# A change to a kernel

A Trainium2 kernel in raw Bass. Each change is traced through the code before it is run; then its result is given, and at the end why.

## The inputs

The reference program's inputs, by name, type and shape:

~~~text
L0_attn_x_bld: float32 [2, 1024, 128]
L0_attn_Wq: float32 [128, 16, 64]
L0_attn_Wkv_down: float32 [128, 32]
L0_attn_Wk_up: float32 [32, 16, 64]
L0_attn_Wv_up: float32 [32, 16, 64]
L0_attn_Wout: float32 [16, 64, 128]
L0_ffn_base_W: float32 [128, 128]
L0_ffn_base_b: float32 [128]
L0_ffn_shared_A: float32 [16, 128]
L0_ffn_shared_B: float32 [128, 16]
L0_ffn_routed_A: float32 [6, 16, 128]
L0_ffn_routed_B: float32 [6, 128, 16]
L0_ffn_router_W: float32 [6, 128]
L0_ffn_router_b: float32 [6]
L0_c: float32 [2, 128]
L0_wmod: float32 [128, 768]
L1_attn_in_proj_w: float32 [384, 128]
L1_attn_in_proj_b: float32 [384]
L1_attn_out_w: float32 [128, 128]
L1_attn_out_b: float32 [128]
L1_ffn_norm_w: float32 [128]
L1_ffn_w_macro: float32 [4, 128]
L1_ffn_w_micro: float32 [4, 2, 128]
L1_ffn_w1: float32 [8, 256, 128]
L1_ffn_w2: float32 [8, 128, 256]
L1_c: float32 [2, 128]
L1_wmod: float32 [128, 768]
~~~

## The kernel

This version passes the check below. Parts that the changes do not touch are left out, as marked.

~~~python
from contextlib import ExitStack
import numpy as np
import concourse.bass as bass
from concourse import mybir
F32 = mybir.dt.float32
F16 = mybir.dt.float16
BF16 = mybir.dt.bfloat16
ALU = mybir.AluOpType
ACT = mybir.ActivationFunctionType
AX = mybir.AxisListType
P = 128
B, L, D = 2, 1024, 128
T = B * L
NT = T // P
CH = 512
NC = T // CH
H0, C0, HD0 = 16, 32, 64
GR = 4
NG = B * H0 // GR
QB = L // P
# ... lines 21 to 26 stand in the diff
SUB = len(SEGS)
DIAG = [k for k, (c, kb, q0) in enumerate(SEGS) if kb >= 4 * c]
PAIRS = SUB // 2
LAG, SUM_LAG = 2, 5
VALUES_FIRST = (1, 5)
BURSTS = [[(4, 0)], [(5, 0)], [(6, 0)], [(0, 0), (2, 0)], [(3, 0)], [(7, 0)], [(1, 0), (5, 1)], [(7, 1)],
          [(4, 1), (6, 1)]]
NB = len(BURSTS)
assert sorted(u for b in BURSTS for u in b) == [(i, h) for i in range(QB) for h in range(1 + (i >= 4))]
PRE, EXTRA = NB + 1, ((1, 1), (3, 1))
# ... lines 37 to 40 left out
def columns(m):
    at = 0
    for i, half in BURSTS[m % NB]:
# ... lines 44 to 46 left out
def burst_table():
# ... lines 48 to 53 left out
    assert m == NB * NG
# ... lines 55 to 63 left out
Q_LOTS = [(0, 1), (1, 2), (2, GR), (GR, NG)]
# ... lines 65 to 70 left out
OUT_AT = [UNITS - 14, UNITS - 12, UNITS - 6]
ROUTE_AT = [5, 6, 8, 9, 10]
LAST_STAGE = 5
LATER_Q = [(n // 2, n % 2) for n in range(2, 2 * NG)]
# ... lines 75 to 81 stand in the diff
            return ctx.enter_context(nc.sbuf_tensor(name, shape, dt))
        def sem(name):
            return ctx.enter_context(nc.semaphore(name))
        bank = [ctx.enter_context(nc.psum_tensor(f"bank{i}", [P, CH], F32)) for i in range(2)]
        stT = ctx.enter_context(nc.psum_tensor("stT", [P, 2, 2 * CH], F32))
        bankY = ctx.enter_context(nc.psum_tensor("bankY", [P, CH], F32))
        bankM = ctx.enter_context(nc.psum_tensor("bankM", [P, CH], F32))
        quad = [stT[:, i // 2, (i % 2) * CH:(i % 2 + 1) * CH] for i in range(4)]
        heads_max = stT[:].rearrange("p a (b t) -> p (a b) t", t=CH)
        identf = sb("identf", [P, P])
# ... lines 92 to 97 stand in the diff
        xc = sb("xc", [P, T])
        sq = sb("sq", [P, T])
        rstd = sb("rstd", [P, T])
        hT = sb("hT", [P, T])
        cT = sb("cT", [P, 2, B])
        csil = sb("csil", [P, 3, 2 * B])
        wmod = sb("wmod", [P, 2, 6 * D])
        mod = sb("mod", [P, 2, 6, B])
        sgn = sb("sgn", [P, 2, 2, B])
        E0, R0 = 6, 16
        NR = R0 * (E0 + 1)
        bwT = sb("bwT", [P, D])
        downT = sb("downT", [P, NR])
        up = sb("up", [NR, D])
# ... lines 112 to 115 left out
        wqkv = sb("wqkv", [P, 3 * D])
# ... lines 117 to 129 left out
        def sa(name, shape, dt=F32):
            return attn.enter_context(nc.sbuf_tensor(name, shape, dt))
        wq_wo = sa("wq_wo", [P, H0, D])
        wk_wv = sa("wk_wv", [P, H0, C0])
        wqT, wo = wq_wo[0:HD0], wq_wo[HD0:P]
        wkT, wvT = wk_wv[0:HD0], wk_wv[HD0:P]
        wkv = sa("wkv", [P, GR, C0])
        qk = sa("qk", [P, H0 * C0])
        vo = sa("vo", [P, H0 // GR, D])
        lat_hi = sa("lat_hi", [P, T], F16)
        lat = sa("lat", [97, T], F16)
        latO = sa("latO", [P, NT, C0])
# ... lines 142 to 165 left out
        wts = sb("wts", [P, NT, 8])
        wx = sb("wx", [P, NT, NR])
# ... lines 168 to 181 left out
        w1h = sb("w1h", [P, 2, E1 * F1], F16)
        w2h = sb("w2h", [P, 2, E1 * F1], F16)
        xnh = sb("xnh", [P, 2, T], F16)
        cT16 = sb("cT16", [104, T], F16)
# ... lines 186 to 193 stand in the diff
            "pool_passed", "proj_done", "x_updated", "out_turned", "out_rows", "stored")}
        x_loaded = [sem(f"x_loaded{c}") for c in range(NC)]
        q_placed = [sem(f"q_placed{i}") for i in range(len(Q_LOTS))]
        N = {n: sem("n_" + n) for n in ("mean", "centred", "squared", "var", "ln", "rstd", "scaled", "h")}
# ... lines 198 to 209 left out
        x_dram = a["x"].rearrange("b (n p) d -> p (b n) d", p=P)
        out_dram = out.rearrange("b (n p) d -> p (b n) d", p=P)
        block = ctx.enter_context(nc.Block())
# ... lines 213 to 219 stand in the diff
        def need(eng, s, v):
            if not isinstance(v, int) or v > 0:
                eng.wait_ge(s, v)
        def windows(eng, body):
            def slot(j):
                body(j, lambda d: (j - d, (j - d) % 2) if 0 <= j - d < NT else None)
            for j in range(6):
                slot(j)
            with eng.Fori(3, NT // 2) as n:
                for p in range(2):
                    body(2 * n + p, lambda d: (2 * n + p - d, (p + d) % 2))
            for j in range(NT, NT + LAST_STAGE):
# ... lines 232 to 235 left out
                return [((b + 1) * L - SHIFT, b * L, SHIFT), (b * L, b * L + SHIFT, CH - SHIFT)]
            return [(b * L + at - SHIFT, b * L + at, CH)]
        def need_low(eng, u):
# ... lines 239 to 245 stand in the diff
            eng.wait_ge(S["sums_ready"], 2 * pp + 2)
        def y_slot_free(eng, g, c):
            if g >= 3:
                eng.wait_ge(S["proj_done"], projected(g - 3, c) + 1)
        def sum_pieces(pp, hs):
            a, b = probs_of(2 * pp)[:, hs], probs_of(2 * pp + 1)[:, hs]
            qa, qb = SEGS[2 * pp % SUB][2], SEGS[(2 * pp + 1) % SUB][2]
            return a[:, :, qb - qa:CH - qa], b[:, :, 0:CH - qb]
        h2_count = sum(len(shifted_pieces(c)) for c in range(NC))
        kT = sq
        oT = rstd
        z = hT
        @block.sync
        def _(sp):
            for c in range(NC):
                sp.dma_start(x_rows[:, 4 * c:4 * c + 4, :], x_dram[:, 4 * c:4 * c + 4, :]).then_inc(x_loaded[c], 16)
                if c == 0:
# ... lines 263 to 276 stand in the diff
            sp.dma_start(rb[:], a["rb"].partition_broadcast(P)).then_inc(W["small_loaded"], 16)
            def place_queries(lot):
                g0, g1 = Q_LOTS[lot]
                sp.wait_ge(S["q_hi_ready"], 2 * g1)
                sp.wait_ge(*((S["q_lo_later"], 2 * g1 - 2) if lot else (S["q_lo_ready"], 2)))
                bq, g2, g3 = g0 // GR, g0 % GR, g0 % GR + g1 - g0
                for j in range(GR):
                    for row, src in ((0, q_hi), (C0, q_lo), (2 * C0, q_hi)):
                        sp.dma_start(q_st[row:row + C0, GR * g0 + j:GR * g1:GR, :],
                                     src[bq][C0 * j:C0 * j + C0, g2:g3, :]).then_inc(q_placed[lot], 16)
            place_queries(0)
            place_queries(1)
            for g in range(NG):
                sp.wait_ge(S["neg_max_ready"], g + 1)
                sp.dma_start(q_st[96:97, GR * g:GR * g + GR, :].rearrange("o j (i t) -> o (j i) t", t=P),
# ... lines 292 to 294 left out
            sp.wait_ge(S["x_updated"], NG)
            sp.dma_start(w1[:], a["w1"]).then_inc(W["w12_loaded"], 16)
            sp.dma_start(w2[:], a["w2"]).then_inc(W["w12_loaded"], 16)
            for c in range(NC):
                sp.wait_ge(S["out_rows"], c + 1)
                sp.dma_start(out_dram[:, 4 * c:4 * c + 4, :], x_rows[:, 4 * c:4 * c + 4, :]).then_inc(S["stored"], 16)
            sp.wait_ge(S["stored"], 16 * NC)
        @block.gpsimd
        def _(pool):
            pool.memset(identf[:], 0.0).then_inc(S["ident_step"], 1)
# ... lines 305 to 310 stand in the diff
            pool.memset(maskb[:], 0.0).then_inc(S["consts"], 1)
            pool.memset(identb[:], 0.0).then_inc(S["consts"], 1)
            pool.wait_ge(S["consts"], 2)
            pool.affine_select(out=identb[:], in_=identb[:], compare_op=ALU.not_equal, fill=1.0, base=0,
                               pattern=[[-1, P]], channel_multiplier=1).then_inc(S["consts"], 1)
            pool.affine_select(out=maskb[:], in_=maskb[:], compare_op=ALU.is_ge, fill=NEG, base=0,
                               pattern=[[-1, P]], channel_multiplier=1).then_inc(S["consts"], 1)
            pool.wait_ge(S["consts"], 4)
            pool.memset(lat[96:97, :], 1.0).then_inc(S["consts"], 1)
            pool.wait_ge(S["consts"], 5)
            pool.memset(ones32[:], 1.0).then_inc(S["consts"], 1)
            pool.memset(part_max[:], -3e38).then_inc(S["consts"], 1)
# ... lines 323 to 328 left out
            pool.affine_select(out=earlier[:], in_=earlier[:], compare_op=ALU.is_ge, fill=0.0, base=-1,
                               pattern=[[1, E0], [-1, E0]], channel_multiplier=0).then_inc(W["pchain"], 1)
            pool.affine_select(out=head_of[:], in_=head_of[:], compare_op=ALU.is_ge, fill=0.0, base=0,
                               pattern=[[-HD1, NH]], channel_multiplier=1).then_inc(W["pchain"], 1)
            pool.affine_select(out=spread[:], in_=spread[:], compare_op=ALU.not_equal, fill=1.0, base=0,
                               pattern=[[-1, E1], [0, P]], channel_multiplier=1).then_inc(W["pchain"], 1)
            pool.affine_select(out=ones_eo[:], in_=ones_eo[:], compare_op=ALU.is_ge, fill=0.0, base=0,
                               pattern=[[-WIN, 2], [0, HD1]], channel_multiplier=1).then_inc(W["pchain"], 1)
            pool.wait_ge(W["pchain"], 9)
            pool.affine_select(out=head_of[:], in_=head_of[:], compare_op=ALU.is_ge, fill=0.0, base=HD1 - 1,
                               pattern=[[HD1, NH]], channel_multiplier=-1).then_inc(W["pchain"], 1)
            pool.affine_select(out=spread[:], in_=spread[:], compare_op=ALU.not_equal, fill=1.0, base=-96,
                               pattern=[[-1, E1], [0, P]], channel_multiplier=1).then_inc(W["pchain"], 1)
            pool.affine_select(out=ones_eo[:], in_=ones_eo[:], compare_op=ALU.is_ge, fill=0.0, base=WIN - 1,
                               pattern=[[WIN, 2], [0, HD1]], channel_multiplier=-1).then_inc(W["pchain"], 1)
# ... lines 344 to 358 left out
            def mask(t):
                for hs in (slice(0, 2), slice(2, 4)):
# ... lines 361 to 363 left out
                    pool.affine_select(out=tri, in_=tri, compare_op=ALU.is_ge, fill=0.0, base=0,
                                       pattern=[[0, 2], [1, P]], channel_multiplier=-1)\
                        .then_inc(S["masked"], 1)
            def add_pair(pp, hs):
                g, p = pp // PAIRS, pp % PAIRS
                pool.wait_ge(S["lat_done"], 2 * pp + 1)
                if 2 * p + 1 in DIAG:
                    pool.wait_ge(S["masked"], 16 * g + 2 * DIAG.index(2 * p + 1) + 2)
                else:
                    pool.wait_ge(S["exp_done"], 8 * pp + 8)
                a, b = sum_pieces(pp, hs)
                pool.tensor_tensor(a, a, b, ALU.add).then_inc(S["sums_ready"], 1)
            for g, c in LATER_Q:
                later_low(g, c)
            for t in range(STEPS + 2):
# ... lines 379 to 382 left out
                pp = (t - 2) // 2
# ... lines 384 to 389 left out
            pool.wait_ge(N["h"], norm_count(2, "h", h2_count))
            pool.wait_ge(W["k_biased"], NC)
            def window(j, stage):
                if stage(2):
# ... lines 394 to 396 left out
                    pool.tensor_copy(hwin[:, q, :], hT[:, bass.ds(i * P, P)]).then_inc(W["hwin_ready"], 1)
                if stage(0):
# ... lines 399 to 402 left out
                    for w in range(2):
                        pool.tensor_tensor(kx[:, q, w],
                                           kT[:, bass.ds(i * P + w * WIN, WIN)].unsqueeze(1).broadcast_to(shape),
                                           head_of[:].unsqueeze(2).broadcast_to(shape), ALU.mult)\
# ... lines 407 to 409 left out
                pool.wait_ge(E["hid_hi"], u + 1)
                pool.tensor_tensor(hidh[:, u % HH, 1, :], hid[:, u % HB, :], hidh[:, u % HH, 0, :], ALU.subtract)\
                    .then_inc(E["hid_lo_odd"], 1)
# ... lines 413 to 431 stand in the diff
                    if c >= 2:
                        pe.wait_ge(N["centred"], norm_count(k, "centred", c - 1))
                    mm(quad[c % 2], mean_w[:], xT[:, c * CH:(c + 1) * CH], start=True, stop=True)\
                        .then_inc(N["mean"], 1)
                def var(c):
                    pe.wait_ge(N["squared"], norm_count(k, "squared", c + 1))
                    if c >= 2:
                        pe.wait_ge(N["ln"], norm_count(k, "ln", c - 1))
                    mm(quad[2 + c % 2], mean_w[:], sq[:, c * CH:(c + 1) * CH], start=True, stop=True)\
                        .then_inc(N["var"], 1)
                for i in range(NC + 1):
                    if i < NC and centre:
# ... lines 444 to 454 stand in the diff
                if c >= 2:
                    pe.wait_ge(S["lat_ready"], c - 1)
                    pe.wait_ge(S["lat_top"], c - 1)
                mm(bank[c % 2][:], wkv[:].rearrange("p r c -> p (r c)"), hT[:, c * CH:(c + 1) * CH],
                   start=True, stop=True).then_inc(S["lat_product"], 1)
            def queries(g, c):
                n = 2 * g + c
                b = g // GR
                if n < 2:
                    pe.wait_ge(N["h"], norm_count(0, "h", c + 1))
# ... lines 465 to 468 left out
                    pe.wait_ge(S["q_staged"], n - 3)
                mm(q_bank(n), qk[:, (g % GR) * P:(g % GR + 1) * P],
                   hT[:, b * L + c * CH:b * L + (c + 1) * CH], start=True, stop=True).then_inc(S["q_product"], 1)
# ... lines 472 to 496 stand in the diff
                parts = list(columns(m))
                diag = [at + width for i, half, at, width in parts if i // 4 == half]
                for i, half, at, width in parts:
                    k0 = bq * L + half * CH
                    for j in range(GR):
                        r = slice(C0 * j, C0 * j + C0)
                        last = mm(quad[j][:, at:at + width], q_hi[bq][r, g % GR, i * P:(i + 1) * P],
                                  lat_hi[r, k0:k0 + width], start=(at == 0), stop=(at + width == CH and not diag))
                for end in diag:
                    for j in range(GR):
                        last = mm(quad[j][:, end - P:end], identb[:], maskb[:], start=False, stop=(end == diag[-1]))
                last.then_inc(S["scores_ready"], 1)
            def turn_max(g):
                pe.wait_ge(S["row_max_ready"], g + 1)
                pe.transpose(quad[2][0:GR * QB, 0:P], row_max[:], identf[:]).then_inc(S["max_turned"], 1)
            def project(n):
                first, c = n // 2 * 2, n % 2
                to = bankM[:] if n < TAIL else quad[c]
# ... lines 515 to 520 left out
            def scores_t(t, part):
# ... lines 522 to 524 left out
                if k == 0 and part == 0:
                    lot = next(i for i, (g0, g1) in enumerate(Q_LOTS) if g0 <= g < g1)
                    pe.wait_ge(q_placed[lot], 16 * 3 * GR)
                    pe.wait_ge(S["max_placed"], 16 * (g + 1))
                for j in (2 * part, 2 * part + 1):
# ... lines 530 to 532 left out
                    mm(bank[e % 2][:, 0:CH - q0], lat[0:97, bq * L + kb * P:bq * L + (kb + 1) * P],
                       q_st[0:97, GR * g + j, c * CH + q0:(c + 1) * CH], start=True, stop=True)\
                        .then_inc(S["st_ready"], 1)
            def values(t):
# ... lines 537 to 545 left out
                for j in range(GR):
                    m = mm(bankY[C0 * j:C0 * j + C0, q0:CH], latO[:, g // GR * QB + kb, :],
                           probs_of(t)[:, j, 0:CH - q0], start=(kb == 0), stop=(kb == 4 * c + 3))
                m.then_inc(S["lat_done"], 1)
            def sums(pp):
                g = pp // PAIRS
                c, kb, q0 = SEGS[2 * pp % SUB]
                v = 2 * g + c
# ... lines 554 to 559 stand in the diff
                    m = mm(bankM[C0 * j:C0 * j + C0, q0:CH], ones32[:], probs_of(2 * pp)[:, j, 0:CH - q0],
                           start=(kb == 0), stop=(kb == 4 * c + 2))
# ... lines 562 to 569 stand in the diff
            pe.wait_ge(S["q_staged"], 2 * NG - 2)
            pe.wait_ge(S["lat_ready"], NC)
            pe.wait_ge(S["latO_ready"], 1)
            pe.wait_ge(S["vo_ready"], 1)
            for t in range(STEPS + SUM_LAG):
                turned, drawn = turn_of(t), project_of(t)
                pp = (t - SUM_LAG) // 2 if t % 2 and t >= SUM_LAG else None
# ... lines 577 to 581 left out
                if first and pp is not None:
                    sums(pp)
# ... lines 584 to 603 left out
            for i in range(NT):
                if i % 4 == 0:
                    pe.wait_ge(N["h"], norm_count(1, "h", i // 4 + 1))
# ... lines 607 to 621 left out
            for c in range(NC):
# ... lines 623 to 626 left out
                mm(outb[c % 2][:], up[:], lowr[:, c % 2, :], start=False, stop=True).then_inc(W["ffn_product"], 1)
                if c + 2 < NC:
                    low(c + 2)
            norm(2, lambda e, c: e.wait_ge(W["x_ffn"], c + 1), True)
# ... lines 631 to 633 left out
            for c in range(NC):
                pe.wait_ge(N["h"], norm_count(2, "h", (3, 3, h2_count, h2_count)[c]))
# ... lines 636 to 697 left out
            def mean(c):
                pe.wait_ge(W["x_att"], (3, 3, 6, 6)[c])
                if c >= 2:
                    pe.wait_ge(N["centred"], norm_count(3, "centred", c - 1))
                mm(quad[c % 2], mean_w[:], xT[:, c * CH:(c + 1) * CH], start=True, stop=True).then_inc(N["mean"], 1)
            def var(k, c):
                pe.wait_ge(N["squared"], norm_count(k, "squared", c + 1))
                if k < 5:
                    pe.wait_ge(N["ln"], norm_count(k, "ln", c + 1) - 2)
# ... lines 707 to 713 left out
                mm(to, mean_w[:], sq[:, c * CH:(c + 1) * CH], start=True, stop=True).then_inc(N["var"], 1)
# ... lines 715 to 747 left out
            def spread_weights(u):
# ... lines 749 to 753 left out
                mm(bankY[:], spread[:, e, :], cT16[:, cs], start=True, stop=True).then_inc(E["cb"], 1)
            def second_product(u):
                q, e = u // E1, u % E1
                need_low(pe, u)
                if e == 0:
                    need(pe, E["z"], q - 1)
                    if q in (3, 5):
                        pe.wait_ge(N["ln"], norm_count(5, "ln", q - 1))
# ... lines 762 to 782 left out
            pe.wait_ge(N["ln"], norm_count(4, "ln", NC))
# ... lines 784 to 788 left out
            for u in range(UNITS):
                k, h, s = next_half(u)
                if s == 1 and k == 1:
                    var(5, 2 * h)
                    var(5, 2 * h + 1)
# ... lines 794 to 803 left out
                second_product(u)
            turn_out(NC - 1)
        @block.scalar
# ... lines 807 to 817 stand in the diff
                        cs = slice(i * CH, (i + 1) * CH)
                        act.wait_ge(N["centred"], norm_count(k, "centred", i + 1))
                        A(sq[:, cs], xc[:, cs], ACT.Square).then_inc(N["squared"], 1)
                    if i >= 1:
                        cs = slice((i - 1) * CH, i * CH)
                        act.wait_ge(N["var"], norm_count(k, "var", i))
# ... lines 824 to 832 stand in the diff
                A(lat_hi[:, cs], bank[c % 2][:], ACT.Copy).then_inc(S["lat_hi"], 1)
                A(lat[0:2 * C0, cs], bank[c % 2][0:2 * C0, :], ACT.Copy).then_inc(S["lat_top"], 1)
            def queries(g, c):
                n = 2 * g + c
                act.wait_ge(S["q_product"], n + 1)
                A(q_hi[g // GR][:, g % GR, c * CH:(c + 1) * CH], q_bank(n), ACT.Copy).then_inc(S["q_hi_ready"], 1)
                if n >= 2:
                    need(act, S["q_lo_later"], n - 3)
                    A(q_stage[n % 2], q_bank(n), ACT.Copy).then_inc(S["q_staged"], 1)
            queries(0, 0)
            queries(0, 1)
            for c in range(NC):
                latents(c)
            def exps(t, part):
# ... lines 847 to 853 left out
                for j in (2 * part, 2 * part + 1):
                    e = 4 * t + j
                    act.wait_ge(S["st_ready"], e + 1)
                    A(probs_of(t)[:, j, 0:width], bank[e % 2][:, 0:width], ACT.Exp).then_inc(S["exp_done"], 1)
            def move_y(g, c):
# ... lines 859 to 861 left out
                A(y_raw[:, c, :], bankY[:], ACT.Copy).then_inc(S["y_moved"], 1)
            def log_sum(g, c):
# ... lines 864 to 866 left out
                A(ln_sum[:, c, :], bankM[:], ACT.Ln).then_inc(S["ln_done"], 1)
            def inverse(g, c):
                act.wait_ge(S["ln_done"], 2 * g + c + 1)
                A(ln_sum[:, c, :], ln_sum[:, c, :], ACT.Exp, scale=-1.0).then_inc(S["inv_ready"], 1)
            def negate_max(g):
# ... lines 872 to 874 left out
                A(neg_max[:], quad[2][0:GR * QB, 0:P], ACT.Copy, scale=-1.0).then_inc(S["neg_max_ready"], 1)
# ... lines 876 to 879 left out
            act.wait_ge(S["latO_ready"], 1)
# ... lines 881 to 898 left out
            A(pr[:, :, 0:E0], lg[:, :, 0:E0], ACT.Exp).then_inc(W["exp_out"], 1)
            act.wait_ge(W["w12_loaded"], 32)
            for dst, src in ((w1h, w1), (w2h, w2)):
                A(dst[:, 0, :], src[:], ACT.Copy, scale=UP).then_inc(W["w_hi"], 1)
            for c in range(NC):
                act.wait_ge(W["wx_turned"], c + 1)
                A(wxT[:, c * CH:(c + 1) * CH], quad[c][0:NR, :], ACT.Copy).then_inc(W["wxT_ready"], 1)
            outb = (bankM, bank[0])
            for c in range(NC):
# ... lines 908 to 910 left out
                A(ffn[:, c % 2, :], outb[c % 2][:], ACT.Identity, bias=bb[:]).then_inc(W["ffn_ready"], 1)
# ... lines 912 to 917 left out
            def window(j, stage):
                if stage(2):
# ... lines 920 to 922 left out
                    A(pw[:, q], sub[:, q], ACT.Exp).then_inc(W["exp_ready"], 1)
# ... lines 924 to 929 left out
                if stage(3):
# ... lines 931 to 933 left out
                    A(pT[:, q], quad[2 + q][:], ACT.Copy).then_inc(W["pT_ready"], 1)
# ... lines 935 to 944 left out
            def square(k, c):
                if k == 3:
                    act.wait_ge(N["centred"], norm_count(3, "centred", c + 1))
                elif k == 4:
                    act.wait_ge(N["h"], norm_count(3, "h", c + 1))
# ... lines 950 to 952 left out
                A(sq[:, cs], (xc if k == 3 else z)[:, cs], ACT.Square).then_inc(N["squared"], 1)
            def inv_root(k, c):
                cs = slice(c * CH, (c + 1) * CH)
                bank_v = quad[2 + c % 2] if k < 5 else (bankM, bank[1])[c % 2][:]
                act.wait_ge(N["var"], norm_count(k, "var", c + 1))
                A(rstd[:, cs], bank_v, ACT.Ln, bias=epsc[:, min(k, 4) - 3:min(k, 4) - 2]).then_inc(N["ln"], 1)
                act.wait_ge(N["ln"], norm_count(k, "ln", c + 1))
                A(rstd[:, cs], rstd[:, cs], ACT.Exp, scale=-0.5).then_inc(N["rstd"], 1)
            def xn_high(k, c):
# ... lines 962 to 964 left out
                A(xnh[:, 0, c * CH:(c + 1) * CH], xc[:, c * CH:(c + 1) * CH], ACT.Copy).then_inc(E["xn_hi"], 1)
            def exp_logits(k, h):
                act.wait_ge(E["exp_in"], 2 * k + h + 1)
                A(pr[:, 0:NT // 2], lg[:, 0:NT // 2], ACT.Exp).then_inc(E["exp_out"], 1)
            def weights_high(k, c):
                act.wait_ge(E["cw_turned"], NC * k + c + 1)
                A(cT16[0:E1, c * CH:(c + 1) * CH], bankM[0:E1, :], ACT.Copy).then_inc(E["c_hi"], 1)
# ... lines 972 to 997 left out
            def silu(u):
                act.wait_ge(E["pre"], u + 1)
                need_low(act, u - HB)
                A(hid[:, u % HB, :], stT[:, u % 2, :], ACT.Silu, scale=1.0 / UP).then_inc(E["act"], 1)
            def hidden_high(u):
                act.wait_ge(E["hid_w"], u + 1)
                need(act, E["y"], u - HH + 1)
                A(hidh[:, u % HH, 0, :], hid[:, u % HB, :], ACT.Copy).then_inc(E["hid_hi"], 1)
# ... lines 1006 to 1028 left out
        def add_ffn(dve, V, c):
            dve.wait_ge(W["ffn_ready"], c + 1)
            cs = slice(c * CH, (c + 1) * CH)
            V.scalar_tensor_tensor(out=xT[:, cs], in0=ffn[:, c % 2, :], scalar=mod[:, 0, 5, c // 2:c // 2 + 1],
                                   in1=xT[:, cs], op0=ALU.mult, op1=ALU.add).then_inc(W["x_ffn"], 1)
# ... lines 1034 to 1039 left out
        def _(dve):
            chain = [0]
            dch = S["gate_step"]
            def link(ins):
                chain[0] += 1
                ins.then_inc(dch, 1)
                dve.wait_ge(dch, chain[0])
            V = nc.vector
            dve.wait_ge(S["csil_step"], 1)
            link(V.tensor_scalar(csil[:, 1, :], csil[:, 0, :], 1.0, None, ALU.add))
            link(V.reciprocal(csil[:, 1, :], csil[:, 1, :]))
            V.tensor_tensor(csil[:, 2, :], cT[:].rearrange("p l b -> p (l b)"), csil[:, 1, :], ALU.mult)\
                .then_inc(S["silu_ready"], 1)
            def centre(k):
                for c in range(NC):
# ... lines 1055 to 1072 stand in the diff
                for c in range(NC):
                    cs = slice(c * CH, (c + 1) * CH)
                    b = c // 2
                    dve.wait_ge(N["rstd"], norm_count(k, "rstd", c + 1))
                    V.scalar_tensor_tensor(out=xc[:, cs], in0=xc[:, cs], scalar=mod[:, l, sc, b:b + 1],
                                           in1=rstd[:, cs], op0=ALU.mult, op1=ALU.mult).then_inc(N["scaled"], 1)
                    dve.wait_ge(N["scaled"], norm_count(k, "scaled", c + 1))
# ... lines 1080 to 1086 stand in the diff
                V.tensor_tensor(lat[64:96, cs], bank[c % 2][64:96, :], lat_hi[64:96, cs], ALU.subtract)\
                    .then_inc(S["lat_ready"], 1)
            def queries(g, c):
                n = 2 * g + c
                dve.wait_ge(S["q_hi_ready"], n + 1)
                cs = slice(c * CH, (c + 1) * CH)
                V.tensor_tensor(q_lo[g // GR][:, g % GR, cs], q_bank(n), q_hi[g // GR][:, g % GR, cs],
# ... lines 1094 to 1105 stand in the diff
                dve.wait_ge(S["scores_ready"], m + 1)
                parts = list(columns(m))
                if len(parts) == 2 and parts[0][3] == parts[1][3]:
                    u0, u1 = (half * QB + i for i, half, at, width in parts)
# ... lines 1110 to 1116 left out
                if m % NB == NB - 1:
# ... lines 1118 to 1120 left out
                    V.tensor_tensor(row_max[:].rearrange("p (j i) -> p j i", j=GR), part_max[:, :, 0:QB],
                                    part_max[:, :, QB:2 * QB], ALU.max).then_inc(S["row_max_ready"], 1)
            def update(n):
                b, c = n // GR, n % 2
                cs = slice(b * L + c * CH, b * L + (c + 1) * CH)
                dve.wait_ge(S["proj_done"], n + 1)
                V.scalar_tensor_tensor(out=xT[:, cs], in0=bankM[:] if n < TAIL else quad[c],
                                       scalar=mod[:, 0, 2, b:b + 1], in1=xT[:, cs], op0=ALU.mult, op1=ALU.add)\
                    .then_inc(S["x_updated"], 1)
            def normalise(g):
                dve.wait_ge(S["inv_ready"], 2 * g + 1)
                dve.wait_ge(S["y_moved"], 2 * g + 1)
                y_slot_free(dve, g, 0)
                V.tensor_tensor(y_n[:, g % 3, 0, :], y_raw[:, 0, :], ln_sum[:, 0, :], ALU.mult)\
# ... lines 1135 to 1141 stand in the diff
                    if (t, part) in BURST_AT:
                        take(BURST_AT[t, part])
                if t % SUB == 1 and t > SUB:
                    normalise(t // SUB - 1)
# ... lines 1146 to 1153 left out
            def softmax_in(x, k):
# ... lines 1155 to 1157 left out
                then(V.tensor_tensor(x, x, m.unsqueeze(3).broadcast_to([P, NT, g, n]), ALU.subtract))
# ... lines 1159 to 1195 left out
            V.tensor_copy(wx[:, :, R0:NR].rearrange("p t (e r) -> p t e r", r=R0),
                          wts[:, :, 0:E0].unsqueeze(3).broadcast_to([P, NT, E0, R0])).then_inc(W["weights_ready"], 1)
# ... lines 1198 to 1209 left out
            V.tensor_scalar(ga2[:], mod[:, 1, 2, :], 2.0, None, ALU.mult).then_inc(W["prep"], 1)
            norm(2, 1, 0, 1, shifted=True)
            dve.wait_ge(W["bias_product"], 1)
            V.tensor_tensor(ob_v[:], bank[0][:, 2 * P:2 * P + 1], ob[:], ALU.add).then_inc(W["prep"], 1)
            for n, (dst, src) in enumerate(((w1h, w1), (w2h, w2))):
                dve.wait_ge(W["w_hi"], n + 1)
                V.scalar_tensor_tensor(out=dst[:, 1, :], in0=src[:], scalar=UP, in1=dst[:, 0, :],
                                       op0=ALU.mult, op1=ALU.subtract).then_inc(W["w_lo"], 1)
# ... lines 1218 to 1236 left out
            def add_attention(c):
                dve.wait_ge(W["att_ready"], c + 1)
                b = c // 2
                for to, at, m in shifted_pieces_back(c):
                    V.scalar_tensor_tensor(out=xT[:, to:to + m], in0=ffn[:, c % 2, at:at + m],
                                           scalar=ga2[:, b:b + 1], in1=xT[:, to:to + m], op0=ALU.mult,
                                           op1=ALU.add).then_inc(W["x_att"], 1)
            def centre_chunk(c):
                cs = slice(c * CH, (c + 1) * CH)
                dve.wait_ge(N["mean"], norm_count(3, "mean", c + 1))
                V.tensor_tensor(xc[:, cs], xT[:, cs], quad[c % 2], ALU.subtract).then_inc(N["centred"], 1)
            def modulate(c):
                cs, b = slice(c * CH, (c + 1) * CH), c // 2
                dve.wait_ge(N["rstd"], norm_count(3, "rstd", c + 1))
# ... lines 1251 to 1423 left out
~~~

## The check

Each version is built for the chip and then run in the instruction-level simulator with its race detector on. The run must end, and the outputs must be finite and agree with the reference within bounds. A version can fail by a data race, a semaphore race, a deadlock, NaN or inf, wrong values, a read of memory that it has not written, or a refusal by the build. The simulator fills memory that was never written with NaN and refuses most reads of bytes that still belong to an earlier tile.

## Change 1, to the kernel above

~~~diff
--- before.py
+++ after.py
@@ -21,6 +21,7 @@
 NH, HD1, WIN, SHIFT = 8, 16, 64, 32
 NGR, E1, F1 = 4, 8, 256
 UP = 64.0
+WARM = 16
 NEG = -1e30
 LN_EPS = 1e-5
 SEGS = [(0, kb, kb * P) for kb in range(4)] + [(1, kb, max(0, kb - 4) * P) for kb in range(QB)]
@@ -75,7 +76,7 @@
 def fills_of(k):
     return list(range(sum(SHARE[:k]), sum(SHARE[:k + 1])))
 def later_q_of(k):
-    return LATER_Q[2 * k:2 * k + 2]
+    return LATER_Q[2 * k:2 * k + 2] if k >= 0 else []
 def program(nc, a, out):
     with ExitStack() as ctx:
         def sb(name, shape, dt=F32):
@@ -92,6 +93,7 @@
         identb = sb("identb", [P, P], BF16)
         maskb = sb("maskb", [P, P], BF16)
         mean_w = sb("mean_w", [P, P])
+        centre_w = sb("centre_w", [P, P])
         epsc = sb("epsc", [P, 2])
         x_rows = sb("x_rows", [P, NT, P])
         xT = sb("xT", [P, T])
@@ -186,8 +188,8 @@
         hid = sb("hid", [P, HB, 2 * CH])
         hidh = sb("hidh", [P, HH, 2, 2 * CH], F16)
         S = {n: sem(n) for n in (
-            "c_loaded", "w_attn_loaded", "ident_step", "consts", "csil_step", "silu_ready", "mod_product",
-            "gate_step", "x_turned", "xT_ready", "qk_product", "qk_ready", "vo_product", "vo_ready", "lat_product",
+            "c_loaded", "gate_loaded", "shift_loaded", "qk_loaded", "w_attn_loaded", "centre_w", "shift_product", "ident_step", "consts", "csil_step", "silu_ready", "mod_product",
+            "gate_step", "gates_moved", "x_turned", "xT_ready", "qk_product", "qk_ready", "vo_product", "vo_ready", "lat_product",
             "lat_hi", "lat_top", "lat_ready", "latO_product", "latO_ready", "q_product", "q_hi_ready", "q_lo_ready", "q_staged", "q_lo_later",
             "scores_ready", "max_taken", "row_max_ready", "max_turned", "max_placed", "neg_max_ready",
             "st_ready", "exp_done", "masked", "lat_done", "sums_ready", "ones_done", "ln_done", "y_moved", "inv_ready", "y_n0_ready", "y_n1_ready",
@@ -213,7 +215,7 @@
         def norm_count(k, name, v):
             if k >= 3 and name in ("squared", "var", "ln", "rstd"):
                 return NC * 3 + FFN_NORMS.index((k, v - 1)) + 1
-            return NC * k + (2 if name == "h" and k == 3 else 0) + v
+            return NC * (k - (name == "mean")) + (2 if name == "h" and k == 3 else 0) + v
         def next_half(u):
             g = u // HALF + 1
             return (g // 2, g % 2, u % HALF) if 0 <= u and g < 4 else (0, 0, -1)
@@ -239,7 +241,8 @@
             if u >= 0:
                 eng.wait_ge(E["hid_lo_odd" if u % 2 else "hid_lo_even"], u // 2 + 1)
         def q_bank(n):
-            return quad[n] if n < 2 else bank[n % 2][:]
+            return quad[2 + n] if n < 2 else bank[n % 2][:]
+        centred = [bank[0][:], bank[1][:], bankY[:], quad[0]]
         def probs_of(t):
             return (probs_b[t // 2 % 2] if t % 2 else probs_a[t // 2 % 3])
         def summed(eng, pp):
@@ -263,14 +266,15 @@
                     sp.dma_start(cT[:, 0, :], a["c0T"]).then_inc(S["c_loaded"], 16)
                     sp.dma_start(cT[:, 1, :], a["c1T"]).then_inc(S["c_loaded"], 16)
                 if c == 1:
-                    sp.dma_start(wmod[:, 0, :], a["wmod0"]).then_inc(S["c_loaded"], 16)
-                    sp.dma_start(wmod[:, 1, :], a["wmod1"]).then_inc(S["c_loaded"], 16)
-            sp.dma_start(wqT, a["wqT"]).then_inc(S["w_attn_loaded"], 16)
-            sp.dma_start(wkT, a["wkT"]).then_inc(S["w_attn_loaded"], 16)
+                    sp.dma_start(wmod[:, 0, 0:2 * D], a["wmod0"][:, 0:2 * D]).then_inc(S["shift_loaded"], 16)
+            sp.dma_start(wqT, a["wqT"]).then_inc(S["qk_loaded"], 16)
+            sp.dma_start(wkT, a["wkT"]).then_inc(S["qk_loaded"], 16)
+            for r in range(GR):
+                sp.dma_start(wkv[:, r, :], a["wkv"]).then_inc(S["qk_loaded"], 16)
             sp.dma_start(wvT, a["wvT"]).then_inc(S["w_attn_loaded"], 16)
             sp.dma_start(wo, a["wo"]).then_inc(S["w_attn_loaded"], 16)
-            for r in range(GR):
-                sp.dma_start(wkv[:, r, :], a["wkv"]).then_inc(S["w_attn_loaded"], 16)
+            sp.dma_start(wmod[:, 0, 2 * D:6 * D], a["wmod0"][:, 2 * D:6 * D]).then_inc(S["gate_loaded"], 16)
+            sp.dma_start(wmod[:, 1, :], a["wmod1"]).then_inc(S["gate_loaded"], 16)
             for dst, name in ((bwT, "bwT"), (downT, "downT"), (up, "up"), (rw, "rw"), (bb, "bb"), (wqkv, "wqkv"),
                               (bqkv, "bqkv"), (owT, "owT"), (ob, "ob"), (nw, "nw"), (wrT, "wrT")):
                 sp.dma_start(dst[:], a[name]).then_inc(W["small_loaded"], 16)
@@ -305,6 +309,10 @@
             pool.wait_ge(S["ident_step"], 1)
             pool.affine_select(out=identf[:], in_=identf[:], compare_op=ALU.not_equal, fill=1.0, base=0,
                                pattern=[[-1, P]], channel_multiplier=1).then_inc(S["ident_step"], 1)
+            pool.memset(centre_w[:], -1.0 / D).then_inc(S["centre_w"], 1)
+            pool.wait_ge(S["centre_w"], 1)
+            pool.affine_select(out=centre_w[:], in_=centre_w[:], compare_op=ALU.not_equal, fill=1.0 - 1.0 / D, base=0,
+                               pattern=[[-1, P]], channel_multiplier=1).then_inc(S["centre_w"], 1)
             pool.memset(mean_w[:], 1.0 / D).then_inc(S["ident_step"], 1)
             pool.memset(epsc[:, 0:1], LN_EPS).then_inc(S["ident_step"], 1)
             pool.memset(epsc[:, 1:2], 1e-6).then_inc(S["ident_step"], 1)
@@ -413,19 +421,50 @@
         @block.tensor
         def _(pe):
             mm = pe.matmul
+            pe.wait_ge(S["ident_step"], 2)
+            for i in range(WARM):
+                mm(bank[1][:, 0:P], identf[:], identf[:], start=True, stop=True)
+            def turn_in(c):
+                pe.wait_ge(x_loaded[c], 16)
+                if c >= 2:
+                    pe.wait_ge(S["xT_ready"], c - 1)
+                for i in range(4):
+                    m = pe.transpose(quad[c % 2][:, i * P:(i + 1) * P], x_rows[:, 4 * c + i, :], identf[:])
+                m.then_inc(S["x_turned"], 1)
+            def centre_in(c):
+                pe.wait_ge(S["xT_ready"], c + 1)
+                mm(centred[c], centre_w[:], xT[:, c * CH:(c + 1) * CH], start=True, stop=True).then_inc(N["centred"], 1)
+            def var_in(c):
+                pe.wait_ge(N["squared"], c + 1)
+                if c >= 2:
+                    pe.wait_ge(N["ln"], c - 1)
+                mm(quad[2 + c % 2], mean_w[:], sq[:, c * CH:(c + 1) * CH], start=True, stop=True).then_inc(N["var"], 1)
+            def modulations(lo, hi):
+                for n in range(lo, hi):
+                    m = mm(bankM[:, n * B:(n + 1) * B], wmod[:, n // 6, n % 6 * D:(n % 6 + 1) * D],
+                           csil[:, 2, n // 6 * B:n // 6 * B + B], start=True, stop=True)
+                return m
+            turn_in(0)
+            turn_in(1)
+            pe.wait_ge(S["centre_w"], 2)
+            centre_in(0)
+            centre_in(1)
+            turn_in(2)
+            turn_in(3)
+            pe.wait_ge(S["shift_loaded"], 16)
+            pe.wait_ge(S["silu_ready"], 1)
+            modulations(0, 2).then_inc(S["shift_product"], 1)
             pe.wait_ge(S["ident_step"], 5)
-            for c in range(NC):
-                pe.wait_ge(x_loaded[c], 16)
-                for i in range(4):
-                    m = pe.transpose(quad[c][:, i * P:(i + 1) * P], x_rows[:, 4 * c + i, :], identf[:])
-                m.then_inc(S["x_turned"], 1)
-            pe.wait_ge(S["c_loaded"], 64)
-            pe.wait_ge(S["silu_ready"], 1)
-            for l in range(2):
-                for j in range(6):
-                    m = mm(bankM[:, (6 * l + j) * B:(6 * l + j + 1) * B], wmod[:, l, j * D:(j + 1) * D],
-                           csil[:, 2, l * B:l * B + B], start=True, stop=True)
-            m.then_inc(S["mod_product"], 1)
+            var_in(0)
+            var_in(1)
+            centre_in(2)
+            centre_in(3)
+            pe.wait_ge(S["qk_loaded"], 16 * 6)
+            for h in range(H0):
+                m = mm(quad[1][:, h * C0:(h + 1) * C0], wqT[:, h, :], wkT[:, h, :], start=True, stop=True)
+            m.then_inc(S["qk_product"], 1)
+            var_in(2)
+            var_in(3)
             def norm(k, x_ready, centre):
                 def mean(c):
                     x_ready(pe, c)
@@ -444,11 +483,6 @@
                         mean(i)
                     if i >= 1:
                         var(i - 1)
-            norm(0, lambda e, c: e.wait_ge(S["xT_ready"], c + 1), True)
-            pe.wait_ge(S["w_attn_loaded"], 16 * 8)
-            for h in range(H0):
-                m = mm(bank[0][:, h * C0:(h + 1) * C0], wqT[:, h, :], wkT[:, h, :], start=True, stop=True)
-            m.then_inc(S["qk_product"], 1)
             pe.wait_ge(S["qk_ready"], 1)
             def latents(c):
                 pe.wait_ge(N["h"], norm_count(0, "h", c + 1))
@@ -472,25 +506,34 @@
             pe.wait_ge(N["ln"], norm_count(0, "ln", NC))
             queries(0, 0)
             queries(0, 1)
-            for c in range(NC):
-                latents(c)
-            for i in range(NT):
-                m = mm(bankY[:, i * C0:(i + 1) * C0], hT[:, i * P:(i + 1) * P], wkv[:, 0, :], start=True, stop=True)
-            m.then_inc(S["latO_product"], 1)
-            for g in range(H0 // GR):
-                for j in range(GR):
-                    h = GR * g + j
-                    m = mm(bankM[C0 * j:C0 * j + C0, g * D:(g + 1) * D], wvT[:, h, :], wo[:, h, :],
-                           start=True, stop=True)
-            m.then_inc(S["vo_product"], 1)
+            latents(0)
+            latents(1)
+            def latent_rows():
+                pe.wait_ge(N["h"], norm_count(0, "h", NC))
+                for i in range(NT):
+                    m = mm(bankY[:, i * C0:(i + 1) * C0], hT[:, i * P:(i + 1) * P], wkv[:, 0, :], start=True, stop=True)
+                m.then_inc(S["latO_product"], 1)
+            def value_weights():
+                pe.wait_ge(S["w_attn_loaded"], 32)
+                for g in range(H0 // GR):
+                    for j in range(GR):
+                        h = GR * g + j
+                        m = mm(bankM[C0 * j:C0 * j + C0, g * D:(g + 1) * D], wvT[:, h, :], wo[:, h, :],
+                               start=True, stop=True)
+                m.then_inc(S["vo_product"], 1)
+            def gate_products():
+                pe.wait_ge(S["gate_loaded"], 32)
+                pe.wait_ge(S["vo_ready"], 1)
+                modulations(2, 12).then_inc(S["mod_product"], 1)
             def burst(m):
                 g = m // NB
                 bq = g // GR
                 if m % NB == 0:
                     pe.wait_ge(S["q_hi_ready"], 2 * g + 2)
                 if m == 0:
-                    pe.wait_ge(S["lat_hi"], NC)
+                    pe.wait_ge(S["lat_hi"], NC // B)
                     pe.wait_ge(S["q_lo_ready"], 2)
+                    pe.wait_ge(N["h"], norm_count(0, "h", NC))
                     pe.wait_ge(S["consts"], 7)
                 else:
                     pe.wait_ge(S["max_taken"], m)
@@ -554,6 +597,8 @@
                 summed(pe, pp)
                 if kb == 0 and v > 0:
                     pe.wait_ge(S["ln_done"], v)
+                if pp == 0:
+                    pe.wait_ge(S["gates_moved"], 1)
                 if kb == 0 and c == 1 and 0 <= g - 2 < TAIL:
                     pe.wait_ge(S["x_updated"], g - 1)
                 for j in range(GR):
@@ -562,8 +607,16 @@
                 m.then_inc(S["ones_done"], 1)
             for m in range(PRE):
                 burst(m)
-                for q in later_q_of(m):
+                if m == 0:
+                    latents(2)
+                    latents(3)
+                for q in later_q_of(m - 1):
                     queries(*q)
+                if m == NB - 2:
+                    latent_rows()
+                    value_weights()
+                if m == NB - 1:
+                    gate_products()
                 if m == NB - 1:
                     turn_max(0)
                     pe.wait_ge(S["neg_max_ready"], 1)
@@ -807,11 +860,35 @@
         def _(act):
             A = nc.scalar.activation
             act.preload_act_table_set("natural_log_exp_and_others")
-            act.wait_ge(S["c_loaded"], 64)
+            act.wait_ge(S["c_loaded"], 32)
             A(csil[:, 0, :], cT[:].rearrange("p l b -> p (l b)"), ACT.Exp, scale=-1.0).then_inc(S["csil_step"], 1)
-            for c in range(NC):
+            def copy_in(c):
                 act.wait_ge(S["x_turned"], c + 1)
-                A(xT[:, c * CH:(c + 1) * CH], quad[c], ACT.Copy).then_inc(S["xT_ready"], 1)
+                A(xT[:, c * CH:(c + 1) * CH], quad[c % 2], ACT.Copy).then_inc(S["xT_ready"], 1)
+            def square_in(c):
+                act.wait_ge(N["centred"], c + 1)
+                A(sq[:, c * CH:(c + 1) * CH], centred[c], ACT.Square).then_inc(N["squared"], 1)
+            def inv_root_in(c):
+                cs = slice(c * CH, (c + 1) * CH)
+                act.wait_ge(N["var"], c + 1)
+                A(rstd[:, cs], quad[2 + c % 2], ACT.Ln, bias=epsc[:, 0:1]).then_inc(N["ln"], 1)
+                act.wait_ge(N["ln"], c + 1)
+                A(rstd[:, cs], rstd[:, cs], ACT.Exp, scale=-0.5).then_inc(N["rstd"], 1)
+            copy_in(0)
+            copy_in(1)
+            square_in(0)
+            square_in(1)
+            copy_in(2)
+            copy_in(3)
+            act.wait_ge(S["ident_step"], 5)
+            inv_root_in(0)
+            inv_root_in(1)
+            square_in(2)
+            square_in(3)
+            act.wait_ge(S["qk_product"], 1)
+            A(qk[:], quad[1], ACT.Copy, scale=HD0 ** -0.5).then_inc(S["qk_ready"], 1)
+            inv_root_in(2)
+            inv_root_in(3)
             def norm(k, eps, centre):
                 for i in range(NC + 1):
                     if i < NC:
@@ -824,9 +901,6 @@
                         A(rstd[:, cs], quad[2 + (i - 1) % 2], ACT.Ln, bias=epsc[:, eps:eps + 1]).then_inc(N["ln"], 1)
                         act.wait_ge(N["ln"], norm_count(k, "ln", i))
                         A(rstd[:, cs], rstd[:, cs], ACT.Exp, scale=-0.5).then_inc(N["rstd"], 1)
-            norm(0, 0, True)
-            act.wait_ge(S["qk_product"], 1)
-            A(qk[:], bank[0][:], ACT.Copy, scale=HD0 ** -0.5).then_inc(S["qk_ready"], 1)
             def latents(c):
                 act.wait_ge(S["lat_product"], c + 1)
                 cs = slice(c * CH, (c + 1) * CH)
@@ -1055,18 +1129,31 @@
                     cs = slice(c * CH, (c + 1) * CH)
                     dve.wait_ge(N["mean"], norm_count(k, "mean", c + 1))
                     V.tensor_tensor(xc[:, cs], xT[:, cs], quad[c % 2], ALU.subtract).then_inc(N["centred"], 1)
-            centre(0)
-            dve.wait_ge(S["mod_product"], 1)
-            link(V.tensor_copy(mod[:].rearrange("p l j b -> p (l j b)"), bankM[:, 0:12 * B]))
-            for j in (1, 4):
-                link(V.tensor_scalar(mod[:, :, j, :], mod[:, :, j, :], 1.0, None, ALU.add))
-            for n, j in enumerate((2, 5)):
-                gate = mod[:, :, j, :]
-                link(V.tensor_scalar(sgn[:, n], gate, 0.0, 2.0, ALU.is_ge, ALU.mult))
-                link(V.tensor_scalar(sgn[:, n], sgn[:, n], -1.0, None, ALU.add))
-                link(V.tensor_tensor(gate, gate, sgn[:, n], ALU.mult))
-                link(V.tensor_scalar(gate, gate, 0.25, None, ALU.max))
-                link(V.tensor_tensor(gate, gate, sgn[:, n], ALU.mult))
+            modf = mod[:].rearrange("p l j b -> p (l j b)")
+            dve.wait_ge(S["shift_product"], 1)
+            link(V.tensor_copy(modf[:, 0:2 * B], bankM[:, 0:2 * B]))
+            link(V.tensor_scalar(mod[:, 0, 1, :], mod[:, 0, 1, :], 1.0, None, ALU.add))
+            for c in range(NC):
+                cs = slice(c * CH, (c + 1) * CH)
+                dve.wait_ge(N["rstd"], c + 1)
+                V.scalar_tensor_tensor(out=xc[:, cs], in0=centred[c], scalar=mod[:, 0, 1, c // 2:c // 2 + 1],
+                                       in1=rstd[:, cs], op0=ALU.mult, op1=ALU.mult).then_inc(N["scaled"], 1)
+                dve.wait_ge(N["scaled"], c + 1)
+                V.tensor_scalar(hT[:, cs], xc[:, cs], mod[:, 0, 0, c // 2:c // 2 + 1], None, ALU.add)\
+                    .then_inc(N["h"], 1)
+            def gates():
+                dve.wait_ge(S["mod_product"], 1)
+                V.tensor_copy(modf[:, 2 * B:12 * B], bankM[:, 2 * B:12 * B]).then_inc(S["gates_moved"], 1)
+                dve.wait_ge(S["gates_moved"], 1)
+                for l, j in ((0, 4), (1, 1), (1, 4)):
+                    link(V.tensor_scalar(mod[:, l, j, :], mod[:, l, j, :], 1.0, None, ALU.add))
+                for n, j in enumerate((2, 5)):
+                    gate = mod[:, :, j, :]
+                    link(V.tensor_scalar(sgn[:, n], gate, 0.0, 2.0, ALU.is_ge, ALU.mult))
+                    link(V.tensor_scalar(sgn[:, n], sgn[:, n], -1.0, None, ALU.add))
+                    link(V.tensor_tensor(gate, gate, sgn[:, n], ALU.mult))
+                    link(V.tensor_scalar(gate, gate, 0.25, None, ALU.max))
+                    link(V.tensor_tensor(gate, gate, sgn[:, n], ALU.mult))
             def norm(k, l, sh, sc, shifted=False):
                 if k:
                     centre(k)
@@ -1080,7 +1167,6 @@
                     for to, at, m in shifted_pieces(c) if shifted else [(c * CH, c * CH, CH)]:
                         V.tensor_scalar(hT[:, to:to + m], xc[:, at:at + m], mod[:, l, sh, b:b + 1], None, ALU.add)\
                             .then_inc(N["h"], 1)
-            norm(0, 0, 0, 1)
             def latents(c):
                 cs = slice(c * CH, (c + 1) * CH)
                 dve.wait_ge(S["lat_hi"], c + 1)
@@ -1094,12 +1180,13 @@
                                 ALU.subtract).then_inc(S["q_lo_ready"], 1)
             queries(0, 0)
             queries(0, 1)
-            for c in range(NC):
-                latents(c)
-            dve.wait_ge(S["vo_product"], 1)
-            V.tensor_copy(vo[:].rearrange("p g d -> p (g d)"), bankM[:]).then_inc(S["vo_ready"], 1)
-            dve.wait_ge(S["latO_product"], 1)
-            V.tensor_copy(latO[:], bankY[:].rearrange("p (n c) -> p n c", c=C0)).then_inc(S["latO_ready"], 1)
+            latents(0)
+            latents(1)
+            def copy_weights():
+                dve.wait_ge(S["latO_product"], 1)
+                V.tensor_copy(latO[:], bankY[:].rearrange("p (n c) -> p n c", c=C0)).then_inc(S["latO_ready"], 1)
+                dve.wait_ge(S["vo_product"], 1)
+                V.tensor_copy(vo[:].rearrange("p g d -> p (g d)"), bankM[:]).then_inc(S["vo_ready"], 1)
             dve.wait_ge(S["consts"], 7)
             def take(m):
                 g = m // NB
@@ -1135,7 +1222,14 @@
                     .then_inc(S["y_n0_ready"], 1)
             for m in range(PRE):
                 take(m)
+                if m == 0:
+                    latents(2)
+                    latents(3)
+                if m == NB - 1:
+                    copy_weights()
             for t in range(STEPS):
+                if t == 1:
+                    gates()
                 if project_of(t) is not None:
                     update(project_of(t))
                 for part in range(2):
~~~

### Trace

1. The diff, in order.
- New `WARM`; `later_q_of(k)` is empty for k < 0.
- New SBUF tensor `centre_w` [128,128] F32, 512 bytes per partition; six new semaphores.
- `norm_count` shifts "mean" down by NC; `q_bank` for n < 2 becomes quad[2+n]; `centred` = bank[0], bank[1], bankY, quad[0].
- Sync: split loads `shift_loaded`, `qk_loaded`, `w_attn_loaded`, `gate_loaded`.
- Pool builds `centre_w`.
- PE: warm-up on bank[1], new input norm, qk product in quad[1], latents 2 and 3 after burst 0, latO/vo products at m=7, gate products at m=8, `gates_moved` before sums(0).
- ACT and DVE: matching new input norm; DVE `gates()` at t=1 and `copy_weights` after take(8).

2. Load counts. `c_loaded` gets 2 DMAs = 32, and ACT waits 32. `shift_loaded` gets 16, wait 16. `qk_loaded` gets wqT, wkT and four wkv = 96, and PE waits 16*6 = 96. `w_attn_loaded` gets wvT and wo = 32, wait 32. `gate_loaded` gets 32, wait 32. Each of these waits is for the full total, as the Trainium skill (DMA: Bandwidth & Descriptors) requires, so no partial completion can satisfy one.

3. Does `ident_step` >= 2 really mean that identf is ready? Pool: memset (1), wait 1, affine_select (2), then centre_w memset, a wait on it, its affine_select, and only then the mean_w memset (3). Each Q7 core takes its instructions in order, so the third increment follows the second. mean_w is first read in var_in(0), after wait 5; epsc likewise on ACT. centre_w is read after its wait for 2, both increments. The diagonal is 1-1/128 and the rest -1/128, so the product is x minus its mean.

4. Input norm, run by hand. PE: turn_in(0), (1) write quad[0], quad[1]. centre_in(0) waits xT_ready 1 and writes bank[0]; centre_in(1) waits 2 and writes bank[1], where the warm matmuls were earlier on the same PE. turn_in(2) overwrites quad[0] after xT_ready 1; turn_in(3) overwrites quad[1] after 2. centre_in(2) writes bankY after 3; centre_in(3) writes quad[0] after 4, so copy_in(2) has finished reading. The qk product then goes to quad[1], whose copy_in(3) is covered by the same 4. var_in(2) waits ln 1 before quad[2]; var_in(3) waits ln 2 before quad[3]. No bank is overwritten early.

5. Can that prologue lock? ACT: copies 0,1; squares 0,1 (centred 1,2); copies 2,3 (x_turned 3,4); inverse roots 0,1 (var 1,2); squares 2,3 (centred 3,4); qk copy; inverse roots 2,3. PE runs the shift product after turn_in(3), needing silu_ready, which DVE gives after csil_step, ACT's first activation. var 0,1 need squared 1,2, already issued; qk needs only loads and PE order; var 2,3 need squared 3,4, which ACT does before it waits for qk_product. Every arrow points backward.

6. DVE reads. `link` copies bankM[:,0:4] after shift_product, then adds 1 to mod[:,0,1]. Each STT takes one PSUM input (`centred[c]`) and rstd from SBUF, legal for VectorE. rstd c+1 follows ln, var, squared and centred, so the data is there. The scalars in mod are behind link's waits, and `scaled` is waited before hT is written.

7. Reuse of the centred banks. latents(0) overwrites bank[0] after h 1; latents(1) bank[1] after h 2; latent_rows bankY after h 4; burst(0) quad[0] after h 4. queries(0,c) write quad[2], quad[3] after ln reaches NC. burst(0) overwrites these after q_hi_ready 2 and q_lo_ready 2. quad[1] is released by qk_ready. The added h wait in burst(0) is exactly what covers centred[3].

8. Is lat_hi >= NC//B = 2 enough for burst(0)? m=0 is i=4, half=0, bq=0, hence keys below column 1024, chunks 0 and 1. The prelude ends at m=9, g=1, still batch 0. Batch 1 comes only after `lat_ready` >= NC, and lat_ready 4 itself follows lat_hi 4. The narrower count is sufficient.

9. Reordered latents and queries. PE: burst(0), latents(2),(3), burst(1), queries n=2,3. DVE: take(0), latents(2),(3), take(1). ACT keeps latents 0..3 in a row; lat_product 3 arrives after burst(0), which needs only counts already given. PE latents(2) waits lat_ready 1 and lat_top 1, given before. LATER_Q has 14 entries; m=1..7 takes [0:2]..[12:14], and m=8,9 take none, so all are issued. PE lines 465-468 and ACT lines 876-879 are left out; the relative order of latents before later queries is unchanged.

10. bankM chain. Shift product, DVE copy, then value_weights after h 4 (which follows the copy on DVE). m=7: latent_rows and value_weights. m=8: burst(8), then gate_products waits vo_ready. DVE gives it after take(8), whose burst is already issued, so that wait cannot lock. modulations(2,12) writes columns 4..23; DVE copies exactly `2 * B:12 * B`. sums(0) runs at t=5 and waits gates_moved 1; DVE's gates run at t=1, needing only mod_product. The first update comes later. mod[:,0,1] is not copied again, and (0,4), (1,1), (1,4) receive their +1 once each.

11. Counts after norm 0. It adds 4 to centred, squared, var, ln, rstd, scaled and h, and 0 to mean. Norm 1 then waits mean 0+v, norm 2 mean 4+v and norm 3 mean 8+v, matching `k - 1`. centred now gets 1..4 from PE and later values from DVE. DVE's increments follow rstd 4, which follows all four of PE's, so no wait for 5 or more can be met by a wrong mix. The gate_step total goes from 15 to 17 in these blocks; link uses its own running count.

12. Warm-up and mixed banks. The warm matmuls read identf only and nobody reads their result; centre_in(1) starts afresh with start=True. ACT reads quad[2] while PE writes quad[3], separate 2 KiB banks. SBUF growth is 512 bytes and the total cannot be formed.

13. Weighing. No fault was met. The riskiest new access is burst(0) writing quad[0] while DVE may still read centred[3]; `pe.wait_ge(N["h"], norm_count(0, "h", NC))` closes it. Next is sums(0) on bankM, closed by `gates_moved`. The remaining risk lies in left-out query lines. The forecast is a pass.

Verdict before the run: it passes the check (chance of passing: 87 in 100).

### Result

The version passed the check.

## Why change 1 passed

A near version deadlocked:

~~~text
DeadlockException: Deadlock detected!
simulate(): machine quiescent with 45 timeline(s) still parked — deadlock:
  core 0 I-157: parked on SemWait { wait: SyncWait { sync_type: semaphore, id: 152, ant_name: Some("out_rows"), wait_mode: sem_ge_imm, wait_value: Some(1), wait_reg: None }, receive_overhead_ns: 0 }
  core 0 I-3616: parked on SemWait { wait: SyncWait { sync_type: semaphore, id: 164, ant_name: Some("n_squared"), wait_mode: sem_ge_imm, wait_value: Some(5), wait_reg: None }, receive_overhead_ns: 29 }
[cut]
~~~

From that version to this one:

~~~diff
--- before.py
+++ after.py
@@ -216,5 +216,5 @@
             if k >= 3 and name in ("squared", "var", "ln", "rstd"):
                 return NC * 3 + FFN_NORMS.index((k, v - 1)) + 1
-            return NC * k + (2 if name == "h" and k == 3 else 0) + v
+            return NC * (k - (name == "mean")) + (2 if name == "h" and k == 3 else 0) + v
         def next_half(u):
             g = u // HALF + 1
~~~

The change takes the mean product out of the first norm: `centre_in` increments `N["centred"]` and nothing in it increments `N["mean"]`. Counts are cumulative, so each later mean wait must drop by NC = 4, while the other names still gain 4 in the first norm. `return NC * (k - (name == "mean")) + ...` does that: the mean waits of norms 1, 2 and 3 start from 0, 4 and 8.

The near version kept `NC * k`. In norm 1, `centre` then waits for mean 5. PE runs `mean(0)` and `mean(1)`, bringing the semaphore to 2, then `var(0)` waits for squared 1*4 + 1 = 5. ACT cannot square before centred 5, and DVE gives that only after mean 5. The message shows this: I-3616 is parked on `n_squared` for 5, the count of `var(0)` in norm 1. I-157, parked on `out_rows` for 1, is the store waiting downstream. The parked mean wait is likely in the cut part. The rule comes from the code: a wait's threshold must not exceed what the increments issued before it can supply.

The other tight place is burst(0) writing quad[0], read as `centred[3]`. `pe.wait_ge(N["h"], norm_count(0, "h", NC))` orders that write after DVE's last read. The `q_lo_ready` wait for 2 above it already does so: DVE issues `queries(0, 0)` and `queries(0, 1)` only after its wait for `scaled` 4, which follows the read of `centred[3]`. The removal of the h wait is not run.

On a chip. No chip run of this version is shown, and a pass in the simulator leaves that open.

The trace in hindsight. Step 11 decided it: norm 0 adds 0 to mean, so the later bases 0, 4 and 8 match `k - 1`, which is the line the near version lacked. Recounted: gate_step goes 15 to 17, LATER_Q holds 14 entries, the gate columns are 4 to 23, and sums(0) falls at t=5. One claim is false: step 7 says the added h wait is exactly what covers `centred[3]`, and step 13 repeats that this wait closes the risk. The `q_lo_ready` wait for 2, which burst(0) already had, covers it as well, so the h wait is not the only guard. Step 13 ranked the burst(0) write to quad[0] as the main risk; that closes too, but the near failure was the mean count. Steps 9 and 10 rested partly on left-out lines, namely the query waits and the `project_of` schedule behind "The first update comes later"; the pass settles both for the checker.

To carry over. When a change removes one stage's increments of a cumulative semaphore but keeps its siblings, recount that semaphore's threshold in every later stage and compare it with the increments really issued before the wait.
